# A change to a kernel

A Trainium2 kernel in Tile. Each change is traced through the code before it is run; then its result is given, and at the end why.

## The inputs

From the reference program:

~~~python
kernel_name = 'mk_xattn_ffn_d4_seqx_r4_9437e5'
~~~

The reference program's inputs, by name, type and shape:

~~~text
x: float32 [16, 256, 256]
ctx_1024: float32 [16, 256, 256]
mask_BxS2_ik0: int32 [16, 256]
L0_xattn_Wq: float32 [256, 256]
L0_xattn_Wk: float32 [256, 256]
L0_xattn_Wv: float32 [256, 256]
L0_ffn_Wg: float32 [8, 256]
L0_ffn_ln_scale: float32 [8, 256]
L0_ffn_ln_bias: float32 [8, 256]
L0_ffn_W1: float32 [8, 256, 64]
L0_ffn_b1: float32 [8, 64]
L0_ffn_W2: float32 [8, 64, 256]
L0_ffn_b2: float32 [8, 256]
L1_xattn_w_q: float32 [256, 256]
L1_xattn_w_kv: float32 [256, 512]
L1_xattn_w_proj: float32 [256, 256]
L1_xattn_b_proj: float32 [256]
L1_xattn_g_x: float32 [256]
L1_xattn_b_x: float32 [256]
L1_xattn_g_kv: float32 [256]
L1_xattn_b_kv: float32 [256]
L1_ffn_Wg: float32 [256, 16]
L1_ffn_W1: float32 [16, 256, 1024]
L1_ffn_A1: float32 [16, 256, 16]
L1_ffn_B1: float32 [16, 16, 1024]
L1_ffn_W2: float32 [16, 1024, 256]
L1_ffn_A2: float32 [16, 1024, 16]
L1_ffn_B2: float32 [16, 16, 256]
L2_xattn_Wq: float32 [256, 256]
L2_xattn_bq: float32 [256]
L2_xattn_Wk: float32 [256, 256]
L2_xattn_bk: float32 [256]
L2_xattn_Wv: float32 [256, 256]
L2_xattn_bv: float32 [256]
L2_xattn_Wo: float32 [256, 256]
L2_xattn_bo: float32 [256]
L2_ffn_ln1_w: float32 [256]
L2_ffn_c_attn_w: float32 [256, 768]
L2_ffn_c_proj_w: float32 [256, 256]
L2_ffn_ln2_w: float32 [256]
L2_ffn_router_w: float32 [256, 8]
L2_ffn_w1: float32 [256, 4096]
L2_ffn_w2: float32 [4096, 256]
L3_xattn_g1: float32 [256]
L3_xattn_b1: float32 [256]
L3_xattn_g2: float32 [256]
L3_xattn_b2: float32 [256]
L3_xattn_Wq: float32 [256, 512]
L3_xattn_Wkv: float32 [256, 1024]
L3_xattn_Wout: float32 [512, 256]
L3_xattn_bout: float32 [256]
L3_ffn_weight: float32 [256, 256]
L3_ffn_bias: float32 [256]
~~~

## The kernel

This version passes the check below. Parts that the changes do not touch are left out, as marked.

~~~python
from contextlib import ExitStack, contextmanager
import ml_dtypes
import numpy as np
import concourse.bass as bass
import concourse.tile as tile
from concourse import bass_isa, mybir
F32 = mybir.dt.float32
BF16 = mybir.dt.bfloat16
BF = ml_dtypes.bfloat16
I32 = mybir.dt.int32
U32 = mybir.dt.uint32
AF = mybir.ActivationFunctionType
# ... lines 13 to 16 left out
P = 128
B = 16
S = 256
D = 256
NI = S // P
NC = D // P
# ... lines 23 to 36 left out
class Stack:
# ... lines 38 to 48 left out
    def side(self, n=10**6, keep=0):
        for _ in range(min(n, len(self.sides) - keep)):
            self.sides.pop(0)()
    def side_sums(self):
        if self.ps_side is not None:
            return self.tile(self.ps_side, [P, 2, S], "side")
        pool, tag = self.ps_spare
        return self.tile(pool, [P, 2, NI, S], tag)[:, 0]
    def name(self, what):
        self.uid += 1
        return f"{what}_{self.uid}"
    @contextmanager
    def psum(self, big, out, one):
        with ExitStack() as ctx:
            pool = lambda name, bufs: ctx.enter_context(
                self.tc.tile_pool(name=self.name(name), bufs=bufs, space=bass.MemoryType.PSUM)
# ... lines 65 to 67 left out
    def tile(self, pool, shape, tag, dtype=F32):
        return pool.tile(shape, dtype, tag=tag, name=self.name(tag))
# ... lines 70 to 98 left out
    def loaded(self, key, shape, dtype=F32):
        t = self.tile(self.keep, shape, key, dtype)
        self.nc.scalar.dma_start(t, self.a[key])
        return t
    def load_rows(self, first, behind):
        nc = self.nc
        for b in range(first, behind):
            t = self.tile(self.keep, [P, NI, D], f"x{b}")
            nc.sync.dma_start(t, self.a["x"][b].rearrange("(i p) d -> p i d", p=P))
            self.x.append(t)
    def context(self, pool, b):
        t = self.tile(pool, [P, NI, D], "ctx")
        self.nc.sync.dma_start(t, self.a["ctx_1024"][b].rearrange("(i p) d -> p i d", p=P))
        return t
    def column(self, pool, key, n):
        t = self.tile(pool, [P, n], key)
        self.nc.sync.dma_start(t, self.a[key])
        return t
    def row(self, pool, key, n=D):
        t = self.tile(pool, [1, n], key)
        self.nc.sync.dma_start(t, self.a[key])
        return t
    def row_all(self, pool, key, n=D):
        t = self.tile(pool, [P, n], key)
        self.nc.sync.dma_start(t, self.a[key].partition_broadcast(P))
        return t
    def matrix(self, pool, src, tag, n):
        t = self.tile(pool, [P, src.shape[0] // P, n], tag)
        self.nc.sync.dma_start(t, src.rearrange("(c p) n -> p c n", p=P))
        return t
    def mean_var(self, pool, src, tag):
# ... lines 130 to 132 left out
        for i in range(NI):
            nc.vector.bn_stats(st[:, i, :], src[:, i, :])
# ... lines 135 to 147 left out
    def centred(self, pool, src, mv, r, tag):
        t = self.tile(pool, [P, NI, D], tag)
        self.centre(t, src, mv, r)
        return t
    def centre(self, into, src, mv, r):
        for i in range(NI):
            self.nc.vector.tensor_scalar(
                into[:, i, :], src[:, i, :], mv[:, i, 0:1], r[:, i : i + 1], ALU.subtract, ALU.mult
            )
    def transposed(self, src, dst, scale=None, shift=None, ps=None):
# ... lines 158 to 160 left out
        for c in range(NC):
            for i in range(NI):
                nc.tensor.transpose(
                    ps[:, c, i * P : (i + 1) * P], src[:, i, c * P : (c + 1) * P], self.ident
# ... lines 165 to 215 left out
    def attention16(self, plan, *, after=None, **how):
# ... lines 217 to 219 left out
        with ExitStack() as ctx:
            pool = lambda name, bufs: ctx.enter_context(
                tc.tile_pool(name=self.name(name), bufs=bufs, reuse_waits="tile")
            )
            self.att1, self.att, self.att3 = pool("a1", 1), pool("a2", 2), pool("a3", 3)
# ... lines 225 to 229 left out
            with tc.manual_schedule(engines=ALL):
# ... lines 231 to 239 left out
                at = lambda b: work[b] if 0 <= b < B else None
                lags = [lag for step in plan for _, lag in step]
                for it in range(-max(lags), B - min(lags)):
                    if self.ready and self.ready.asked <= it + 4 < B:
                        self.fetches += self.ready.fetched(it + 4)
                    for s in range(8):
                        self.scores(at(it), at(it + 1), s)
# ... lines 247 to 251 left out
                        for piece, lag in plan[s]:
                            if piece == "chores":
                                for _ in range(min(3, len(self.chores)) if it >= 0 else 0):
                                    self.chores.pop(0)()
                            elif at(it + lag):
                                getattr(self, "do_" + piece.rstrip("0123"))(at(it + lag), *map(int, piece[len(piece.rstrip("0123")):]))
                        if at(it + 1) or at(it - 2):
                            for jobs in [self.fetches or self.puts] + ([self.puts] if s in (1, 3) else []):
                                if jobs:
                                    if at(it + 1):
                                        self.in_step(at(it + 1), s)
# ... lines 263 to 289 left out
    def do_results(self, w):
        if self.ready:
            if "results" not in w:
                w["results"] = self.ready.combine(w["b"])
            for _ in range(3):
# ... lines 295 to 313 left out
    def do_q(self, w, t=None):
# ... lines 315 to 320 left out
        ps = self.half(w, "psq", how["wq"], w["xT"], t)
# ... lines 322 to 334 left out
    def do_k(self, w, t):
        nc, how = self.nc, self.how
        ps = self.half(w, "psk", how["wk"], w["cT"], t)
# ... lines 338 to 344 left out
    def half(self, w, key, m, src, t):
        if t == 0:
            w[key] = self.tile(self.ps_1, [P, 2, S], "ps1")
        for c in range(NC):
            self.nc.tensor.matmul(
                w[key][:, t, :], m[:, c, t * P : (t + 1) * P], src[:, c, :], start=c == 0, stop=c == NC - 1
            )
        return w[key]
    def half_of_rows(self, w, key, src, m, i):
        if i == 0:
            w[key] = self.tile(self.ps_1, [P, NI, D], "ps1")
        for c in range(NC):
            self.nc.tensor.matmul(
                w[key][:, i, :], src[:, c, i * P : (i + 1) * P], m[:, c, :], start=c == 0, stop=c == NC - 1
            )
        return w[key]
    def do_v(self, w, i):
        nc, how = self.nc, self.how
        ps = self.half_of_rows(w, "psv", w["cT"], how["wv"], i)
# ... lines 364 to 367 left out
        into, part = v[:, :, :, 0:16], heads(ps)
        if how.get("relu"):
            nc.scalar.activation(into, part, AF.Relu)
        else:
            nc.scalar.copy(into, part)
    def scores(self, we, wm, s):
        nc, causal, masked, scale = self.nc, self.is_causal, self.masked, self.how["scale"]
        t, e, jj = s // 4, s // 2 % 2, s % 2
        rows = lambda j: slice(32 * j, 32 * j + (32 if e else 16))
        group = lambda j: slice(32 * j, 32 * j + 32)
# ... lines 378 to 381 left out
        for i in range(NI):
            at = slice(i * P, (i + 1) * P)
            for u in range(2):
                if we:
# ... lines 386 to 388 left out
                    nc.tensor.matmul(
                        pe[:, u, i, lo:S], k[rows(j), t, at], q[rows(j), t, lo:S], start=True, stop=False
                    )
                if wm:
# ... lines 393 to 395 left out
                    nc.tensor.matmul(
                        pm[:, u, i, 0:hi], q[rows(j), t, at], k[rows(j), t, 0:hi], start=True,
                        stop=not (causal or masked),
                    )
                if we:
                    j = 2 * jj + u
                    sel = self.sel[:, e, :] if not masked else we["fill"][:, e, at]
# ... lines 403 to 411 left out
            if wm and causal:
                for g in range(4):
                    for u in range(2):
                        rows_of = group(2 * (1 - jj) + u)
                        nc.tensor.matmul(
                            pm[:, u, i, at], self.parts[rows_of, g], self.causal[rows_of, g], start=False, stop=g == 3
# ... lines 418 to 433 left out
        if wm:
            into = wm["max"][:, t, :, 2 * (1 - jj) : 2 * (1 - jj) + 2, e, 0].rearrange("p i u -> p u i")
            if causal:
                for i in range(NI):
                    nc.vector.tensor_reduce(
                        into[:, :, i], pm[:, :, i, 0 : (i + 1) * P], AX.X, ALU.max, negate=True
                    )
            else:
                nc.vector.tensor_reduce(into, pm, AX.X, ALU.max, negate=True)
# ... lines 443 to 453 left out
        ps = self.tile(self.ps_1, [P, S], "ps1", BF16)
# ... lines 455 to 477 left out
    def do_quotients(self, w, t):
        nc = self.nc
        if t == 0:
            w["o"] = self.tile(self.att1, [P, NI, D], "o")
        ps = self.tile(self.ps_1, [P, NI, 2, P], "ps1")
# ... lines 483 to 485 left out
        ps = ps.rearrange("p i e (j r) -> p i (e j) r", r=32)
# ... lines 487 to 505 left out
        ps = self.half_of_rows(w, "pso", w["oT"], self.how["wo"], i)
# ... lines 507 to 509 left out
    def weights16(self, name, out=True):
        keys = ("wq", "wk", "wv") + (("wo",) if out else ())
        return {k: self.matrix(self.aw, self.a[name + k], k, D) for k in keys}
# ... lines 513 to 522 left out
    def attention64(self, *, after, **how):
        nc, tc = self.nc, self.tc
        self.how, self.after = how, after
        plan = [[(p[:-2], int(p[-2:])) for p in step.split()] for step in self.PLAN64]
        with ExitStack() as ctx:
            pool = lambda name, bufs, **kw: ctx.enter_context(
                tc.tile_pool(name=self.name(name), bufs=bufs, reuse_waits="tile", **kw)
            )
            space = dict(space=bass.MemoryType.PSUM)
            self.att1, self.att, self.pTs = pool("a1", 1), pool("a2", 2), pool("a4", 4)
            self.ps_m, self.ps_t, self.ps_1 = pool("ps_m", 2, **space), pool("ps_t", 1, **space), pool("ps_1", 3, **space)
            with tc.manual_schedule(engines=ALL):
                work = [{"b": b, "P": {}, "PT": {}, "oT": None} for b in range(B)]
                at = lambda b: work[b] if 0 <= b < B else None
                self.ps_spare, self.v_free = (self.ps_m, "psm"), (2,)
                self.ready.standing(self.att1)
                for it in range(-3, B + 3):
                    if self.ready.asked <= it + 3 < B:
                        self.fetches += self.ready.fetched(it + 3)
                    for s in range(8):
                        self.side(2 if it < 0 else 10**6)
                        for piece, lag in plan[s]:
                            name = piece.rstrip("0123")
                            if piece == "chores":
                                for _ in range(min(3, len(self.chores))):
# ... lines 548 to 551 left out
                            elif at(it + lag):
                                getattr(self, name + "64")(at(it + lag), *map(int, piece[len(name) :]))
# ... lines 554 to 569 left out
    def results64(self, w):
        if "results" not in w:
            w["results"] = self.ready.combine(w["b"])
        for _ in range(2):
# ... lines 574 to 584 left out
    def half64(self, m, src, t):
        ps = self.tile(self.ps_1, [P, 2, S], "ps1")
        for u in range(2):
            for c in range(NC):
                self.nc.tensor.matmul(
                    ps[:, u, :], m[:, c, (2 * t + u) * P : (2 * t + u + 1) * P], src[:, c, :],
# ... lines 591 to 598 left out
    def scores64(self, w, t):
        q, k = w["q"], w["k"]
        pm = w["pm", t] = self.tile(self.ps_m, [P, 2, NI, S], "psm")
        for i in range(NI):
            for u in range(2):
                rows = slice(HD * u, HD * u + HD)
# ... lines 605 to 610 left out
        p, pm = self.tile(self.pTs, [P, 2, NI, S], "P"), w.pop(("pm", t))
# ... lines 612 to 628 left out
        ps = self.tile(self.ps_t, [P, NI, S], "pst")
# ... lines 630 to 646 left out
    def p64(self, w, i):
        nc, xs, wo = self.nc, self.x[w["b"]][:, i, :], self.how["wo"]
        ps = self.tile(self.ps_1, [P, D], "ps1")
# ... lines 650 to 652 left out
    def weights64(self, pool):
        return {k: self.tile(pool, [P, 4 if k == "wo" else NC, D if k == "wo" else HN * HD], k) for k in ("wq", "wk", "wv", "wo")}
# ... lines 655 to 658 left out
    def layer0(self):
        nc, tc, a = self.nc, self.tc, self.a
        with ExitStack() as ctx:
            own = ctx.enter_context(tc.tile_pool(name="l0", bufs=1))
            w = self.weights16("L0_", out=False)
            r = Routed(self, own, e=8, k=1, run=8, hidden=64, gate="L0_wg", tag="L0")
            t = {}
            def weights(one):
                t["w1"] = self.tile(one, [P, NC, 8, 64], "w1")
                for c in range(NC):
                    nc.sync.dma_start(t["w1"][:, c], a["L0_w1"][:, c * P : (c + 1) * P, :].rearrange("e p h -> p e h"))
                for key in ("ls", "lb"):
                    t[key] = self.tile(one, [P, NC, 8], key)
                    nc.sync.dma_start(t[key], a["L0_" + key].rearrange("(c p) e -> p c e", p=P))
                t["b1"] = self.tile(one, [64, 8], "b1")
                nc.sync.dma_start(t["b1"], a["L0_b1"])
                nc.sync.dma_start(r.w2[0:64], a["L0_w2"].rearrange("e h d -> h e d"))
                nc.sync.dma_start(r.w2[64:65], a["L0_b2"])
            def scaled(one):
                both = self.tile(one, [P, 8, NC * 64 + 1], "w1b")
                nc.vector.memset(both, 0.0)
                for c in range(NC):
                    nc.vector.tensor_tensor(
                        both[:, :, c * 64 : (c + 1) * 64], t["w1"][:, c], bcast(t["ls"][:, c], 2, 64), ALU.mult
                    )
                ps = self.tile(self.ps_1, [64, 8], "ps1")
                for e in range(8):
                    for c in range(NC):
                        nc.tensor.matmul(
                            ps[:, e : e + 1], t["w1"][:, c, e, :], t["lb"][:, c, e : e + 1],
                            start=c == 0, stop=c == NC - 1,
                        )
                nc.vector.tensor_tensor(both[0:64, :, NC * 64], ps, t["b1"], ALU.add)
                nc.sync.dma_start(r.w1.rearrange("(e p) n -> p e n", p=P), both)
            def after(b, rows):
                mv = self.mean_var(self.att, rows, "i")
                rs = self.rstd(self.att, mv, "i", True)
                yield
                xn = self.centred(self.att, rows, mv, rs, "rn")
                yield
                yield from r.route(self.att, b, xn)
            self.begin1()
            with tc.tile_pool(name="l0w", bufs=1) as one:
                load = lambda first: lambda: self.load_rows(first, min(first + 4, B))
                clear, *zeros = r.clear(one)
                self.chores += [load(4), r.constants, clear, r.begin, lambda: weights(one), load(8)]
                self.chores += [load(12), self.load1, *zeros]
                for n, fill in enumerate(self.ahead1.fills()):
                    self.chores.insert(8 + 2 * n, fill)
                self.chores.insert(10, lambda: scaled(one))
                self.attention16("L0", relu=True, scale=0.25, after=after, later=self.ahead1, rows=lambda: self.load_rows(1, 4), **w)
            self.next_weights = {k: self.matrix(self.aw, a["L1_" + k], k, D) for k in ("wq", "wo")}
            with self.low_rank1():
                r.experts(AF.Gelu, head=(14, 10), each=1, keep=10, sides=True)
    def begin1(self):
        self.held1 = ExitStack()
        self.right = lambda name, bufs, held=self.held1: held.enter_context(
            self.tc.tile_pool(name=name, bufs=bufs, side="right")
        )
        one, a = self.right("l1a", 1), self.a
        w = {k: self.tile(one, [P, NC, D], k) for k in ("wk", "wv")}
        scale, shift = self.tile(one, [P, 2], "gkv"), self.tile(one, [P, 2], "bkv")
        def load1():
            for k in ("wk", "wv"):
                self.nc.sync.dma_start(w[k], a["L1_" + k].rearrange("(c p) n -> p c n", p=P))
            self.nc.sync.dma_start(scale, a["L1_gkv"])
            self.nc.sync.dma_start(shift, a["L1_bkv"])
        self.load1 = load1
        self.ahead1 = Ahead(self, self.right, "L1", **w, norm=True, scale=scale, shift=shift, masked=True)
    @contextmanager
    def low_rank1(self):
        nc, a = self.nc, self.a
        own = self.right("l1", 1)
        r = self.routed1 = Routed(self, own, e=16, k=4, run=4, hidden=1024, gate="L1_wg", tag="L1")
        with ExitStack() as held:
            lora = self.right("lora", 3, held)
            def load(e):
                def go():
                    nc.sync.dma_start(r.w2[:, e], a["L1_w2"][e].rearrange("(f p) d -> p f d", p=P))
                return go
            def low_rank(e, half):
# ... lines 740 to 770 stand in the diff
            pieces.insert(6, r.begin)
            sums = [low_rank(e, half) for e in range(4) for half in range(2)]
            self.sides += [sums[0][0], sums[1][0]]
            for n, (_, first, second) in enumerate(sums):
                if n % 2 == 0:
                    self.sides.append(load(n // 2))
                self.sides += [*pieces[:2], *(read for read, *_ in sums[n + 2 : n + 3]), first, second]
                del pieces[:2]
            self.sides += pieces
            yield
    def layer1(self):
        r, w = self.routed1, self.next_weights
        with self.held1:
            self.held2 = ExitStack()
            pool = lambda name, bufs: self.held2.enter_context(self.tc.tile_pool(name=name, bufs=bufs))
            one = pool("l2x", 1)
            kv = {k: self.matrix(self.aw, self.a["L2_" + k], k, D) for k in ("wk", "wv")}
            self.ahead2 = Ahead(
                self, pool, "L2", **kv, k_add=self.column(one, "L2_bk", 2), v_add=self.row_all(one, "L2_bv")
            )
            with self.tc.tile_pool(name="l1x", bufs=1) as own:
                col = lambda key: self.column(own, key, 2)
                def after(b, rows):
                    mv = self.mean_var(self.att, rows, "i")
                    rs = self.rstd(self.att, mv, "i")
                    yield
                    xn = self.centred(self.att, rows, mv, rs, "rn")
                    yield
                    yield from r.route(self.att, b, xn)
                self.attention16(
                    "L1", scale=0.25, q_twice=True, q_scale=col("L1_gx"), q_shift=col("L1_bx"), masked=True,
                    o_add=self.row_all(own, "L1_bo"), after=after, ahead=self.ahead1, later=self.ahead2, **w,
                )
            w = self.next_weights = {k: self.matrix(self.aw, self.a["L2_" + k], k, D) for k in ("wq", "wo")}
            r.experts(AF.Gelu_apprx_tanh, head=(8, 4), sides=True)
    def layer2_attention(self):
        w = self.next_weights
        with self.held2, self.tc.tile_pool(name="l2a", bufs=1) as own:
            self.attention16(
                "L2", scale=0.25, q_add=self.column(own, "L2_bq", 2), o_add=self.row_all(own, "L2_bo"),
                ahead=self.ahead2, banks=(3, 1, 1), **w,
            )
    def layer2_ffn(self, loads, w3):
        nc, tc, a = self.nc, self.tc, self.a
        with ExitStack() as ctx:
            own = ctx.enter_context(tc.tile_pool(name="l2", bufs=1))
            w = self.weights16("L2f_")
            ln1 = self.column(own, "L2f_ln1", 2)
            r = Routed(
                self, own, e=8, k=2, run=8, hidden=512, gate="L2f_wg", tag="L2", scale=self.column(own, "L2f_ln2", 2),
                w1=a["L2f_w1"],
            )
            def load(e):
                def go():
                    at = slice(e * 512, e * 512 + 512)
                    nc.sync.dma_start(r.w2[:, e], a["L2f_w2"][at, :].rearrange("(f p) d -> p f d", p=P))
                return go
            self.chores += [r.constants, *(load(e) for e in range(3)), r.begin, *(load(e) for e in range(3, 8)), *loads]
            def after(b, rows):
                mv = self.mean_var(self.att, rows, "i")
                rs = self.rstd(self.att, mv, "i")
                yield
                xn = self.centred(self.att, rows, mv, rs, "rn")
                nc.gpsimd.tensor_tensor(self.x[b], self.x[b], rows, ALU.add)
                yield
                yield from r.route(self.att, b, xn)
            self.held3 = ExitStack()
            pool = lambda name, bufs: self.held3.enter_context(self.tc.tile_pool(name=name, bufs=bufs, side="right"))
            one = pool("l3x", 1)
            col = lambda key: self.column(one, key, 2)
            self.ahead3 = Ahead(
                self, pool, "L3", wk=w3["wk"], wv=w3["wv"], norm=True, scale=col("L3_g2"), shift=col("L3_b2"),
            )
            self.attention16(
                "L2f", own=True, causal=True, scale=0.25, q_twice=True, q_scale=ln1, inner=True, after=after,
                later=self.ahead3, **w
            )
            r.experts(AF.Gelu, head=(12, 7), each=1, keep=24, sides=True)
    def layer3_attention(self, w):
        nc, a = self.nc, self.a
        with self.held3, self.tc.tile_pool(name="l3", bufs=1) as own:
            col = lambda key: self.column(own, key, 2)
# ... lines 853 to 869 left out
    def fp8_scale(self, pool, sums, amax, tag):
        nc = self.nc
        row = self.tile(sums, [P, 2, S], "ps1")[0:1, 0, 0:P]
# ... lines 873 to 880 left out
    def fp8_rounded(self, pool, src, s, s20, dst, n):
        nc = self.nc
        t, big = self.tile(pool, [P, NC, n], "t8"), self.tile(pool, [P, NC, n], "big8")
        nc.scalar.activation(big, src, AF.Copy, scale=s20)
        nc.scalar.activation(t, src, AF.Copy, scale=s)
# ... lines 886 to 890 left out
    def layer3(self, out, w):
        nc, tc = self.nc, self.tc
        with ExitStack() as ctx:
# ... lines 894 to 896 left out
            wt, bias = self.tile(one, [P, NC, D], "w"), self.tile(one, [3, D], "bias")
# ... lines 898 to 900 left out
            wq = self.tile(one, [P, NC, D], "wq8", BF16)
            def scaled(sums, values, tag):
                n = values.shape[-1]
                ps = self.tile(sums, [P, 2, S], "ps1")[:, 0, 0:n]
# ... lines 905 to 911 left out
            def rounded():
# ... lines 913 to 919 left out
                self.fp8_rounded(one, wt, both[:, 0:1], both[:, 1:2], wq, D)
# ... lines 921 to 925 left out
            sums, ps_1 = (ctx.enter_context(tc.tile_pool(name=n, bufs=b, **space)) for n, b in (("pss", 2), ("psq", 4)))
            with tc.manual_schedule(engines=ALL):
                x_max = self.tile(one, [P, 1], "x_max")
                nc.vector.tensor_reduce(x_max, self.x_maxes, AX.X, ALU.max)
                s, inv = self.fp8_scale(one, sums, x_max, "x")
# ... lines 931 to 935 left out
                three = scaled(sums, three, "x")
                nc.vector.tensor_scalar(bias, bias, three[0:3, 0:1], ws[0:3, 0:1], ALU.mult, ALU.mult)
                bias3 = self.tile(one, [3, D], "bias3", BF16)
                for n in range(3):
                    part = self.tile(one, [3, D], f"part{n}", BF16)
# ... lines 941 to 943 left out
                    at = self.ident[0:3, n : n + 1]
                    if n == 0:
                        nc.vector.tensor_scalar(bias3, part, at, None, ALU.mult)
                    else:
                        nc.vector.scalar_tensor_tensor(bias3, part, at, bias3, ALU.mult, ALU.add)
# ... lines 949 to 953 left out
                for b in range(B):
                    ps = self.tile(ps_1, [P, NI, D], "psq")
# ... lines 956 to 963 left out
                    o = self.tile(two, [P, NI, D], "o16", BF16)
# ... lines 965 to 967 left out
    def run(self, out):
        self.load_rows(0, 1)
        self.constants()
        self.sent = self.tile(self.dram, [8 * Routed.region, D], "sent")
        self.results = self.tile(self.dram, [Routed.most * P, D], "results")
# ... lines 973 to 975 left out
        with self.tc.tile_pool(name="l3w", bufs=1) as pool:
# ... lines 977 to 979 left out
class Ahead:
    def __init__(self, stack, pool, name, *, wk, wv, norm=False, scale=None, shift=None, k_add=None, v_add=None, masked=False):
        s = self.s = stack
        self.one, self.two, self.four = (pool(what, n) for what, n in (("ahead1", 1), ("ahead2", 2), ("ahead4", 4 if norm else 3)))
# ... lines 984 to 1046 left out
    def turn(self, w):
        w["cT"] = self.s.tile(self.two, [P, NC, S], "cT")
        self.s.transposed(w["ctx"], w["cT"], self.scale, self.shift, self.s.side_sums())
    def keys(self, w, h):
# ... lines 1051 to 1054 left out
        ps = s.side_sums()
# ... lines 1056 to 1070 left out
    def values(self, w):
        s, nc = self.s, self.s.nc
        ps = s.side_sums()
# ... lines 1074 to 1080 left out
        into, part = v[:, :, :, 0:16], heads(ps)
        if self.v_add is not None:
            nc.vector.tensor_tensor(into, part, heads(bcast(self.v_add, 1, NI)), ALU.add)
        else:
            nc.scalar.copy(into, part)
        (nc.scalar if self.v_add is None else nc.sync).dma_start(self.v[w["b"]], v)
    def values64(self, w, i):
        s, nc = self.s, self.s.nc
        v = w["v"] = w.get("v", s.vs[s.v_free[w["b"] % len(s.v_free)]].rearrange("p i h d -> p i (h d)"))
        ps = s.side_sums().rearrange("p u n -> p (u n)")
# ... lines 1091 to 1095 left out
class Routed:
    rows = B * S
    region = rows + P
    most = 132
    def __init__(self, stack, pool, *, e, k, run, hidden, gate, tag, scale=None, w1=None):
# ... lines 1101 to 1106 left out
        self.tiles = self.rows * k * run // e // P + (run - 1 if self.by_choice else 0)
# ... lines 1108 to 1115 left out
        if self.small:
            self.w2 = tile([hidden + 1, run, D], "rw2")
        else:
            self.w2 = tile([P, run, self.nf, D], "rw2")
        self.wg = tile([P, NC, e], "rwg")
        self.c, self.todo = {}, [(self.wg, s.a[gate].rearrange("(c p) e -> p c e", p=P))]
        def load(key, shape, dtype=F32, part=None):
            t = self.c[key] = tile(shape, key, dtype)
            src = s.a[f"{key}_{tag}"] if f"{key}_{tag}" in s.a else s.a[key]
            self.todo.append((t, src if part is None else src[:, 0:part]))
# ... lines 1126 to 1142 left out
    def constants(self):
        for t, src in self.todo:
            self.nc.sync.dma_start(t, src)
    def begin(self):
        self.nc.vector.tensor_copy(self.next, self.c["c_base"])
    def clear(self, pool):
        z = self.s.tile(pool, [P, 4, D], "zeros")
        into = self.s.results.rearrange("(p r) d -> p r d", p=P)
# ... lines 1151 to 1154 left out
        def some(r):
            return lambda: [self.nc.sync.dma_start(into[:, r + n : r + n + 4, :], z) for n in (0, 4) if r + n < self.most]
        return [first, *(some(r) for r in range(0, self.most, 8))]
    def route(self, pool, b, xn):
# ... lines 1159 to 1188 left out
        here = slice(NI * b, NI * (b + 1))
# ... lines 1190 to 1195 left out
        ps = s.tile(s.ps_1, [P, 3, run], "ps1")
# ... lines 1197 to 1216 left out
        def put(i, j):
            def go():
# ... lines 1219 to 1223 left out
                if self.scatters:
                    s.tc.declare_no_dep(go, group=self.group, reason="each row has a place of its own")
# ... lines 1226 to 1246 left out
    def ends(self, pool):
# ... lines 1248 to 1250 left out
        rows, whole = tile([P, run], "rows"), tile([P, run], "whole", I32)
# ... lines 1252 to 1256 left out
        sums, end = tile([P, run, run], "sums"), tile([P, run], "end")
        tt(sums, bcast(n, 1, run), c["c_upto"], ALU.mult)
        nc.vector.tensor_reduce(end, sums, AX.X, ALU.add)
# ... lines 1260 to 1269 left out
        expert, before, most = tile("expert"), tile("before"), tile("most")
# ... lines 1271 to 1285 left out
    def indices(self, pool, rows, n, end):
# ... lines 1287 to 1289 left out
        shift, edge, more = tile([P, run], "shift"), tile([P, run], "edge"), tile([P, run], "more")
# ... lines 1291 to 1302 left out
        if self.by_choice:
            def of(x, tag):
# ... lines 1305 to 1309 left out
            shift = of(shift, "of_shift")
            yield
            edge = of(edge, "of_edge")
            yield
            more = of(more, "of_more")
# ... lines 1315 to 1319 left out
        at = tile(list(pos.shape), "at")
        tt(at, pos, edge, ALU.is_ge)
        tt(at, at, more, ALU.mult)
        yield
        tt(at, at, shift, ALU.add)
        tt(at, at, pos, ALU.add)
        nc.vector.tensor_copy(index, at)
        yield
    def experts(self, func, head=(0, 0), each=0, keep=0, sides=False):
        s, nc, tc, a = self.s, self.nc, self.s.tc, self.s.a
        run, hidden = self.run, self.hidden
        w2 = self.w2.rearrange("p e d -> p (e d)") if self.small else self.w2.rearrange("p e f d -> p (e f d)")
        unit = hidden if self.small else NC * hidden
        eng = mybir.EngineType
        why = "worked out from counts of rows, which bound it"
# ... lines 1335 to 1338 left out
        with ExitStack() as ctx:
# ... lines 1340 to 1352 left out
            both = s.tile(one, [P, 3], "both")
# ... lines 1354 to 1369 left out
            def registers(t):
                if t % 8 == 0:
                    at = slice(t, min(t + 8, P))
                    _, r = nc.values_load_multi_w_load_instructions(
                        regs[:, 0, at], engines=[eng.SP], min_val=0, max_val=far,
                        skip_runtime_bounds_check_because=why,
                    )
                    _, p = nc.values_load_multi_w_load_instructions(
                        regs[:, 1, at], engines=[eng.PE], min_val=0, max_val=most,
                        skip_runtime_bounds_check_because=why,
                    )
                    _, w = nc.values_load_multi_w_load_instructions(
                        regs[:, 2, at], engines=[eng.SP], min_val=0, max_val=w1_most,
# ... lines 1383 to 1386 left out
            def load(start):
                x = s.tile(eight, [P, D], "ex")
                go = nc.sync.dma_start(x, self.sent[bass.ds(start, P), :]).ins
                for put in self.scatters:
                    tc.add_manual_dep(go, put.name, DATA, reason="rows of any scatter")
                return x
            def load_w1(at):
                ws = []
                for g in range(self.groups):
                    ws.append(s.tile(w1s, [P, self.w1.shape[-1]], "ew1"))
                    nc.sync.dma_start(ws[-1], self.w1[bass.ds(at + g * P, P), :])
# ... lines 1398 to 1408 left out
            def hiddens(t, ws, xT):
# ... lines 1410 to 1419 left out
                for g, w in enumerate(ws):
                    ph = s.tile(ps, [P, 4, P], "psh")
                    for f in range(4):
                        for c in range(NC):
                            at = c * self.wide + f * P
                            nc.tensor.matmul(
                                ph[:, f, :], w[:, at : at + P], xT[:, c, :], start=c == 0, stop=c == NC - 1
# ... lines 1427 to 1429 left out
            def result(into, place, hT):
                py = s.tile(ps1, [P, D], "psy")
                if self.small:
                    nc.tensor.matmul(py, hT, w2[:, bass.ds(place * 4, D)], start=True, stop=True)
                else:
                    for f in range(self.nf):
                        nc.tensor.matmul(
                            py, hT[:, f, :], w2[:, bass.ds(place + f * D, D)], start=f == 0, stop=f == self.nf - 1
                        )
                y = s.tile(four, [P, D], "ey")
                nc.scalar.copy(y, py)
                nc.scalar.dma_start(self.results[into, :], y)
# ... lines 1442 to 1453 left out
            for t in range(many):
# ... lines 1455 to 1471 left out
                result(slice(t * P, (t + 1) * P), places[t], hT.pop(t))
# ... lines 1473 to 1478 left out
            with tc.If(more > many):
# ... lines 1480 to 1487 left out
                nc.vector.tensor_scalar(late[:, 1, :], expert, float(unit), None, ALU.mult)
                nc.vector.tensor_scalar(late[:, 2, :], expert, float(w1_unit), None, ALU.mult)
                with tc.For_i(0, left, 1) as t:
                    start = nc.values_load(late[:, 0, bass.ds(t, 1)], engines=[eng.SP], max_val=far, **limits)
                    place = nc.values_load(late[:, 1, bass.ds(t, 1)], engines=[eng.PE], max_val=most, **limits)
                    at = nc.values_load(late[:, 2, bass.ds(t, 1)], engines=[eng.SP], max_val=w1_most, **limits)
                    result(bass.ds((t + many) * P, P), place, hiddens(0, load_w1(at), turned(load(start))))
            s.ready = self
    def standing(self, pool):
        self.turns = []
        for u in range(2):
            y = self.s.tile(pool, [P, NI, self.slots, D], f"fetched{u}")
            if not self.by_choice:
                self.nc.vector.memset(y, 0.0)
            self.turns.append(y)
        for b in range(self.asked):
            for go in self.fetched(b):
                go()
    def fetched(self, b):
        def fetch(i, j):
            return lambda: self.nc.gpsimd.indirect_dma_start(
                out=self.turns[b % 2][:, i, j, :], out_offset=None, in_=self.results,
                in_offset=bass.IndirectOffsetOnAxis(ap=self.index[:, NI * b + i, j : j + 1], axis=0),
                bounds_check=self.all_tiles * P - 1, oob_is_err=False,
            )
        return [fetch(i, j) for i in range(NI) for j in range(self.slots)]
    def combine(self, b):
        nc, y, xs = self.nc, self.turns[b % 2], self.s.x[b]
        if self.k == 1:
            yield nc.vector.tensor_tensor(xs, y[:, :, 0, :], xs, ALU.add)
            return
        for i in range(NI):
            for j in range(self.slots):
                yield nc.vector.scalar_tensor_tensor(
                    xs[:, i, :], y[:, i, j, :], self.gates[:, NI * b + i, j : j + 1], xs[:, i, :],
                    ALU.mult, ALU.add,
                )
def split(w):
    w = w.reshape(*w.shape[:-1], 2, 2, 4, 16)
    return np.swapaxes(w, -3, -2).reshape(*w.shape[:-4], 256)
def columns(v):
    return np.ascontiguousarray(v.reshape(-1, P).T)
def laid_out(i):
    i = {k: np.asarray(v) for k, v in i.items()}
    a = {k: i[k] for k in ("x", "ctx_1024", "mask_BxS2_ik0")}
    place = np.arange(P) % 32
    a["c_ident"] = np.eye(P, dtype=np.float32)
    a["c_ident_b"] = a["c_ident"].astype(BF)
    a["c_odd"] = (place >= 16).astype(np.float32)[:, None]
    a["c_sel_col"] = np.stack([(place // 3 == e).astype(np.float32) for e in range(2)], 1)
    a["c_sel_max"] = np.repeat(a["c_sel_col"][:, :, None], P, 2).astype(BF)
    is_fill = (place >= FILL_ROW) & (place < FILL_ROW + 3)
    a["c_fill_ones"] = np.repeat(is_fill[:, None], P, 1).astype(BF)
    fill, col = 4.0 * MASK_FILL, np.zeros(P, np.float32)
    for n in range(3):
        part = float(np.float32(fill).astype(BF))
        col[place == FILL_ROW + n] = part
        fill -= part
    a["c_fill_col"] = col[:, None]
    above = np.arange(P)[None, :] > np.arange(P)[:, None]
    parts = lambda m: np.tile(m.reshape(4, 32, P).swapaxes(0, 1), (4, 1, 1)).astype(BF)
    a["c_parts"], a["c_causal"] = parts(np.eye(P)), parts(np.where(above, CAUSAL_FILL, 0.0))
    every = lambda x: np.broadcast_to(np.asarray(x, np.float32), (P, *np.shape(x)))
    for tag, (e, k, run) in {"L0": (8, 1, 8), "L1": (16, 4, 4), "L2": (8, 2, 8)}.items():
        a[f"c_below_{tag}"] = every(np.tril(np.ones((run, run)), -1))
        a[f"c_upto_{tag}"] = every(np.tril(np.ones((run, run))))
    a["c_before"] = np.triu(np.ones((P, P)), 1).astype(BF)
    a["c_ones_b"] = np.ones((P, P), BF)
    a["c_jk"] = every(np.arange(2))
    a["c_base"] = every(np.arange(8) * Routed.region)
    a["c_p"] = np.arange(P, dtype=np.float32)[:, None]
    a["c_tile_no"] = np.arange(Routed.most, dtype=np.float32)[None]
    a["L0_wq"], a["L0_wk"] = split(i["L0_xattn_Wq"].T), split(i["L0_xattn_Wk"].T)
    a["L0_wv"] = i["L0_xattn_Wv"].T
    a["L0_wg"], a["L0_ls"], a["L0_lb"] = i["L0_ffn_Wg"].T, i["L0_ffn_ln_scale"].T, i["L0_ffn_ln_bias"].T
    a["L0_w1"], a["L0_b1"] = i["L0_ffn_W1"], i["L0_ffn_b1"].T
    a["L0_w2"], a["L0_b2"] = i["L0_ffn_W2"], i["L0_ffn_b2"][None]
    a["L1_wq"], a["L1_wk"] = split(i["L1_xattn_w_q"]), split(i["L1_xattn_w_kv"][:, :D])
    a["L1_wv"], a["L1_wo"] = i["L1_xattn_w_kv"][:, D:], i["L1_xattn_w_proj"]
    a["L1_bo"] = i["L1_xattn_b_proj"]
# ... lines 1568 to 1575 stand in the diff
    a["L2_bv"], a["L2_bo"] = i["L2_xattn_bv"], i["L2_xattn_bo"]
    qkv = i["L2_ffn_c_attn_w"]
    a["L2f_wq"], a["L2f_wk"], a["L2f_wv"] = split(qkv[:, :D]), split(qkv[:, D : 2 * D]), qkv[:, 2 * D :]
    a["L2f_wo"] = i["L2_ffn_c_proj_w"]
    a["L2f_ln1"], a["L2f_ln2"] = columns(i["L2_ffn_ln1_w"]), columns(i["L2_ffn_ln2_w"])
    a["L2f_wg"], a["L2f_w2"] = i["L2_ffn_router_w"], i["L2_ffn_w2"]
    a["L2f_w1"] = i["L2_ffn_w1"].reshape(NC, P, 8, 512).transpose(2, 1, 0, 3).reshape(8 * P, NC * 512)
    a["L3_wq"], a["L3_wk"] = i["L3_xattn_Wq"], i["L3_xattn_Wkv"][:, :512]
    a["L3_wv"], a["L3_wo"] = i["L3_xattn_Wkv"][:, 512:], i["L3_xattn_Wout"]
    for k in ("g1", "b1", "g2", "b2"):
        a["L3_" + k] = columns(i["L3_xattn_" + k])
    a["L3_bo"] = i["L3_xattn_bout"][None]
    a["L3_w"], a["L3_bias"] = i["L3_ffn_weight"].T, i["L3_ffn_bias"][None]
    return {k: np.ascontiguousarray(v) for k, v in a.items()}
def kernel(**inputs):
    import concourse.bacc as bacc
    from concourse.bass_utils import run_bass_kernel_spmd
    nc = bacc.Bacc("TRN2", target_bir_lowering=False, num_devices=1)
    arrays = {f"in_{k}": v for k, v in laid_out(inputs).items()}
    aps = {
        k[3:]: nc.dram_tensor(k, v.shape, mybir.dt.from_np(v.dtype), kind="ExternalInput").ap()
        for k, v in arrays.items()
    }
    out = nc.dram_tensor("out", (B, S, D), F32, kind="ExternalOutput").ap()
    with tile.TileContext(nc) as tc, ExitStack() as ctx:
        Stack(ctx, tc, aps).run(out)
    r = run_bass_kernel_spmd(nc, [arrays], core_ids=[0])
    return r.results[0]["out"]
~~~

## The check

Each version is built for the chip and then run in the instruction-level simulator with its race detector on. The run must end, and the outputs must be finite and agree with the reference within bounds. A version can fail by a data race, a semaphore race, a deadlock, NaN or inf, wrong values, a read of memory that it has not written, or a refusal by the build. The simulator fills memory that was never written with NaN and refuses most reads of bytes that still belong to an earlier tile. Tile gives a tile its slot at its first write; tiles of one tag take their slots in the order in which the code first writes them, while other ready work may be reordered; a deadlock over slots is found when the kernel is built.

## Change 1, to the kernel above

~~~diff
--- before.py
+++ after.py
@@ -740,31 +740,28 @@
                 at = slice(half * 512, half * 512 + 512)
                 t = {}
                 def read():
-                    for key, n, src in (
-                        ("a1", D, a["L1_a1t"][e]), ("b1", 512, a["L1_b1"][e, :, at]),
-                        ("a2", 512, a["L1_a2t"][e, :, at]), ("b2", D, a["L1_b2"][e]),
-                    ):
-                        t[key] = self.tile(lora, [16, n], key)
-                        nc.sync.dma_start(t[key], src)
+                    low = t["low"] = self.tile(lora, [P, 2, P + D], "low")
+                    nc.sync.dma_start(low, a["L1_low"][2 * e + half])
                     t["w1"] = self.tile(lora, [P, NC, 512], "w1")
                     nc.sync.dma_start(t["w1"], a["L1_w1"][e, :, at].rearrange("(c p) f -> p c f", p=P))
+                def products(low, sums):
+                    for n in (0, 2, 1, 3):
+                        rows = slice(32 * n, 32 * n + 16)
+                        nc.tensor.matmul(sums[n], low[rows, 0:P], low[rows, P : P + D], start=True, stop=True)
                 def first():
+                    ps = [self.side_sums() for _ in range(NC)]
+                    products(t["low"][:, 0, :], [ps[n // 2][:, n % 2, :] for n in range(4)])
                     for c in range(NC):
-                        ps = self.side_sums().rearrange("p u n -> p (u n)")
-                        nc.tensor.matmul(ps, t["a1"][:, c * P : (c + 1) * P], t["b1"], start=True, stop=True)
                         into = t["w1"][:, c, :]
-                        nc.vector.tensor_tensor(into, ps, into, ALU.add)
+                        nc.vector.tensor_tensor(into, ps[c].rearrange("p u n -> p (u n)"), into, ALU.add)
                     row = (2 * e + half) * P
                     nc.sync.dma_start(r.w1[row : row + P, :], t["w1"].rearrange("p c f -> p (c f)"))
                 def second():
-                    for f in range(0, 4, 2):
-                        ps = self.side_sums()
-                        for u in range(2):
-                            nc.tensor.matmul(
-                                ps[:, u, :], t["a2"][:, (f + u) * P : (f + u + 1) * P], t["b2"], start=True, stop=True
-                            )
-                        into = r.w2[:, e, 4 * half + f : 4 * half + f + 2, :]
-                        nc.vector.tensor_tensor(into, ps, into, ALU.add)
+                    ps = [self.side_sums() for _ in range(2)]
+                    products(t["low"][:, 1, :], [ps[n // 2][:, n % 2, :] for n in range(4)])
+                    for u in range(2):
+                        into = r.w2[:, e, 4 * half + 2 * u : 4 * half + 2 * u + 2, :]
+                        nc.vector.tensor_tensor(into, ps[u], into, ALU.add)
                 return read, first, second
             r.constants()
             pieces, self.sides = self.sides, []
@@ -1568,8 +1565,16 @@
     for k in ("g_x", "b_x", "g_kv", "b_kv"):
         a["L1_" + k.replace("_", "")] = columns(i["L1_xattn_" + k])
     a["L1_wg"], a["L1_w1"], a["L1_w2"] = i["L1_ffn_Wg"], i["L1_ffn_W1"][:4], i["L1_ffn_W2"][:4]
-    a["L1_a1t"], a["L1_b1"] = i["L1_ffn_A1"][:4].transpose(0, 2, 1), i["L1_ffn_B1"][:4]
-    a["L1_a2t"], a["L1_b2"] = i["L1_ffn_A2"][:4].transpose(0, 2, 1), i["L1_ffn_B2"][:4]
+    low = np.zeros((4, 2, 4, 32, 2, P + D), np.float32)
+    for n in range(4):
+        for h in range(2):
+            at = slice(512 * h + 128 * n, 512 * h + 128 * n + P)
+            of = slice(512 * h + 256 * (n % 2), 512 * h + 256 * (n % 2) + D)
+            low[:, h, n, 0:16, 0, 0:P] = i["L1_ffn_A1"][:4, P * (n // 2) : P * (n // 2) + P, :].transpose(0, 2, 1)
+            low[:, h, n, 0:16, 0, P:] = i["L1_ffn_B1"][:4, :, of]
+            low[:, h, n, 0:16, 1, 0:P] = i["L1_ffn_A2"][:4, at, :].transpose(0, 2, 1)
+            low[:, h, n, 0:16, 1, P:] = i["L1_ffn_B2"][:4]
+    a["L1_low"] = low.reshape(8, P, 2, P + D)
     a["L2_wq"], a["L2_wk"] = split(i["L2_xattn_Wq"]), split(i["L2_xattn_Wk"])
     a["L2_wv"], a["L2_wo"] = i["L2_xattn_Wv"], i["L2_xattn_Wo"]
     a["L2_bq"], a["L2_bk"] = columns(split(i["L2_xattn_bq"])), columns(split(i["L2_xattn_bk"]))
~~~

### Trace

1. The diff, hunk by hunk.
- `read`: four `[16, n]` tiles (tags `a1`, `b1`, `a2`, `b2`) become one tile `low`, `[P, 2, P + D]` = `[128, 2, 384]` fp32, in pool `lora` (3 slots), filled by one DMA from `a["L1_low"][2 * e + half]`.
- New `products`: four matmuls in the order n = 0, 2, 1, 3, with operands on partitions `32n : 32n + 16`, each `start=True, stop=True`.
- `first`: takes both `side_sums()` tiles before any matmul; each `[128, 512]` output becomes two `[128, 256]` halves.
- `second`: likewise two `side_sums()` tiles at once, then two adds into `r.w2`.
- `laid_out`: four keys removed, `L1_low` built as `(4, 2, 4, 32, 2, 384)` and reshaped to `(8, 128, 2, 384)`.

2. Layout and first reads. After the reshape, index 0 is `2 * e + h` and the partition is `32 * n + r`. Index 0 (e = 0, half 0), 3 (e = 1, half 1) and 7 (e = 3, half 1) lie within 8. The DMA writes all 128 partitions, with zeros in rows 16 to 31 of each group, so the matmuls read only written bytes. The removed keys were read only in the old `read` among the printed lines. `low` takes 3072 bytes per partition per slot; the old four took 1024 + 2048 + 2048 + 1024 = 6144. SBUF use falls.

3. Values in `first`. Group n holds A1 rows `128 * (n // 2)` onward, transposed, and B1 columns `of`. For h = 1:
- n = 0: c = 0, columns 512:768, into `ps[0][:, 0, :]`.
- n = 1: c = 0, columns 768:1024, into `ps[0][:, 1, :]`.
- n = 2: c = 1, columns 512:768, into `ps[1][:, 0, :]`.
- n = 3: c = 1, columns 768:1024, into `ps[1][:, 1, :]`.

`ps[c]` read as `p (u n)` is therefore A1[c] times B1[:, 512:1024], the old product. For h = 0 the columns shift down by 512 with the same match.

4. Values in `second`. Group n holds A2 rows `512h + 128n` onward and the whole B2. Its output goes to `ps[n // 2][:, n % 2, :]`, and `ps[u]` is added to `r.w2[:, e, 4 * half + 2u : 4 * half + 2u + 2, :]`. So chunk n lands at f = `4 * half + n`; for half 1, n = 3 that is f = 7 with A2 rows 896:1024. This equals the old `f + u` indexing.

5. Operand legality. Both operands of matmul n start at partition 0, 32, 64 or 96 of SBUF, and the output starts at PSUM partition 0. The Trainium skill, "TensorE: Matmul & The Clock Gate", gives the row tile position as the start partition of both operands, at 0/32/64/96. Contraction 16, 128 output partitions and 256 fp32 columns fit within one bank. Each add has one PSUM input. All are legal.

6. Slots. Can two `side_sums()` tiles be live together? `products` writes `ps[0]` (n = 0) and then `ps[1]` (n = 2), and `ps[0]` is released only after its add, which needs n = 1. With one slot, n = 2 waits for that release. Outside a manual schedule the scheduler could issue n = 1 ahead of n = 2, since the first writes stay in order. Inside `manual_schedule` the written order would form a cycle. The number of slots of `ps_side`, or of `ps_spare` during layer 0's `experts`, is set in lines left out. The one printed assignment, `(self.ps_m, "psm")` with 2 slots, belongs to `attention64`. The printed lines neither show nor exclude a deadlock.

7. Banks. A `ps_side` tile is `[P, 2, S]` fp32, 2 × 256 × 4 = 2048 bytes, exactly one bank. The fallback takes `[:, 0]` of `[P, 2, NI, S]`, the first 2048 bytes of a 4096-byte tile, again one bank. In both cases the halves `[:, 0, :]` and `[:, 1, :]` share a bank, on all four quadrants. TensorE issue order for one call:
- n = 0: row tile 0, bank A, bytes 0:1024.
- n = 2: row tile 64, bank B, bytes 0:1024.
- n = 1: row tile 32, bank A, bytes 1024:2048.
- n = 3: row tile 96, bank B, bytes 1024:2048.

Bank A receives writes from row tiles 0 and 32, bank B from row tiles 64 and 96. In the old code every one of these matmuls read partitions 0:16, a single row tile, so the pairing is new.

8. Written-bits. The `start=True` of n = 1 clears the bits over bank A, not the data. Nothing accumulates afterwards, so the half from n = 0 stays readable. No fault arises here.

9. Does anything keep n = 0 and n = 1 apart? The Trainium skill, "PSUM — Partial Sum Buffer", states that different row tiles must not access one bank at the same time, that software has to synchronise them, and that such a pair was measured to raise the collision error. Step 5's page describes matmuls on distinct row groups running concurrently, starting about 4 ns apart, in order at start and end but overlapping. A 256-column matmul streams for over 100 ns. The intervening n = 2 uses a third row group, so it delays n = 1 by a few nanoseconds, not by a completion. The two outputs cover disjoint bytes of one tile, so there is no data dependency between them. Tile gives two TensorE instructions queue order only, which does not suffice across row tiles. `products` contains no wait. On the printed lines, n = 0 with n = 1 and n = 2 with n = 3 are unordered writes to one bank.

10. Is the order 0, 2, 1, 3 a recognised guard? The passing `scores` uses `rows(j)` with j = `2 * jj + u` and writes `pe[:, u, i, ...]`. If `pe` is `[P, 2, NI, S]`, as `pm` is in `scores64`, each u covers 2048 bytes, so each row tile has its own bank; the allocation of `pe` is left out. The causal matmuls write `pm[:, u, i, at]` from `group(2 * (1 - jj) + u)`, the row group tied to u again. The printed code thus separates row tiles by bank and gives no example of separation by one intervening matmul. Step 9 stands.

11. Remaining places. The adds read `ps[c]` after both writers through Tile's dependencies. The store to `r.w1` and the `load(e)` into `r.w2` are unchanged. `low` now lives from `read` to `second`; the side order holds at most three alive (reads 0, 1, 2 before `first` 0; read 3 after `second` 0), equal to the 3 slots.

12. Weighing. Values, layout, legality and SBUF space close. A slot deadlock would be met first, at build, but it depends on an unseen slot count. The bank conflict follows from printed lines and is present in every call of `products`, from `first` of e = 0, half 0. The main doubt is whether the race detector treats the intervening matmul on another bank as sufficient ordering. The forecast is a PSUM bank conflict between row tiles 0 and 32, reported as a data race.

Verdict before the run: it fails with a data race (chance of passing: 36 in 100).

### Result

The version failed with a data race.

~~~text
PsumBankConflict: PSUM bank conflict (core 0): PE WRITE(side_1438_6045) and the earlier PE WRITE(side_1438_6045) both use PSUM bank 4, partitions 0-31, and nothing orders them: the earlier instruction is PE instruction #3509 and engine PE is only synchronized with PE instructions through #3508. PSUM collision: two Tensor Engine matmuls from different row tiles (stationary operands at SBUF partitions 0 and 32, tiling mode 32x128) write the same PSUM bank quadrant (partitions 0-127 and 0-127) without ordering. The PE array runs different row tiles of one tiling mode concurrently; on trn2 this is NRT error 1004 (PSUM_COLLISION) at 4 or more fp32 columns per matmul and silently wrong sums at 1-2 columns.
Prior Instruction I-6047 :  PE Matmult wait:S[Activation_49]>=305 out=[dt.float32@side_1438_6045_set:[[512, 128], [1, 256]]] in=[dt.float32@low_1426_6007_set+128:[[768, 16], [1, 256]], dt.float32@low_1426_6007_set:[[768, 16], [1, 128]]] start_tensor_calc=True stop_tensor_calc=True tile_size=(32, 128) tile_position=(0, 0) 
Current Instruction I-6049 :  PE Matmult out=[dt.float32@side_1438_6045_set+256:[[512, 128], [1, 256]]] in=[dt.float32@low_1426_6007_set+24704:[[768, 16], [1, 256]], dt.float32@low_1426_6007_set+24576:[[768, 16], [1, 128]]] start_tensor_calc=True stop_tensor_calc=True tile_size=(32, 128) tile_position=(32, 0)  update:S[PE_49]+=3
~~~

## Trying a fix

Step 9 already found this fault. I-6047 is the n = 0 matmul of `products` at row tile 0, I-6049 is n = 1 at row tile 32. Both write `side_1438_6045`, bank 4, at offsets 0 and 256, with nothing ordering them. The fix here gives each bank in a call of `products` a single row tile.

~~~diff
--- before.py
+++ after.py
@@ -741,5 +741,5 @@
                 t = {}
                 def read():
-                    low = t["low"] = self.tile(lora, [P, 2, P + D], "low")
+                    low = t["low"] = self.tile(lora, [64, 4, P + D], "low")
                     nc.sync.dma_start(low, a["L1_low"][2 * e + half])
                     t["w1"] = self.tile(lora, [P, NC, 512], "w1")
@@ -747,9 +747,9 @@
                 def products(low, sums):
                     for n in (0, 2, 1, 3):
-                        rows = slice(32 * n, 32 * n + 16)
-                        nc.tensor.matmul(sums[n], low[rows, 0:P], low[rows, P : P + D], start=True, stop=True)
+                        rows, u = slice(32 * (n // 2), 32 * (n // 2) + 16), n % 2
+                        nc.tensor.matmul(sums[n], low[rows, u, 0:P], low[rows, u, P : P + D], start=True, stop=True)
                 def first():
                     ps = [self.side_sums() for _ in range(NC)]
-                    products(t["low"][:, 0, :], [ps[n // 2][:, n % 2, :] for n in range(4)])
+                    products(t["low"][:, 0:2, :], [ps[n // 2][:, n % 2, :] for n in range(4)])
                     for c in range(NC):
                         into = t["w1"][:, c, :]
@@ -759,5 +759,5 @@
                 def second():
                     ps = [self.side_sums() for _ in range(2)]
-                    products(t["low"][:, 1, :], [ps[n // 2][:, n % 2, :] for n in range(4)])
+                    products(t["low"][:, 2:4, :], [ps[n // 2][:, n % 2, :] for n in range(4)])
                     for u in range(2):
                         into = r.w2[:, e, 4 * half + 2 * u : 4 * half + 2 * u + 2, :]
@@ -1566,14 +1566,14 @@
         a["L1_" + k.replace("_", "")] = columns(i["L1_xattn_" + k])
     a["L1_wg"], a["L1_w1"], a["L1_w2"] = i["L1_ffn_Wg"], i["L1_ffn_W1"][:4], i["L1_ffn_W2"][:4]
-    low = np.zeros((4, 2, 4, 32, 2, P + D), np.float32)
+    low = np.zeros((4, 2, 2, 32, 2, 2, P + D), np.float32)
     for n in range(4):
         for h in range(2):
             at = slice(512 * h + 128 * n, 512 * h + 128 * n + P)
             of = slice(512 * h + 256 * (n % 2), 512 * h + 256 * (n % 2) + D)
-            low[:, h, n, 0:16, 0, 0:P] = i["L1_ffn_A1"][:4, P * (n // 2) : P * (n // 2) + P, :].transpose(0, 2, 1)
-            low[:, h, n, 0:16, 0, P:] = i["L1_ffn_B1"][:4, :, of]
-            low[:, h, n, 0:16, 1, 0:P] = i["L1_ffn_A2"][:4, at, :].transpose(0, 2, 1)
-            low[:, h, n, 0:16, 1, P:] = i["L1_ffn_B2"][:4]
-    a["L1_low"] = low.reshape(8, P, 2, P + D)
+            low[:, h, n // 2, 0:16, 0, n % 2, 0:P] = i["L1_ffn_A1"][:4, P * (n // 2) : P * (n // 2) + P, :].transpose(0, 2, 1)
+            low[:, h, n // 2, 0:16, 0, n % 2, P:] = i["L1_ffn_B1"][:4, :, of]
+            low[:, h, n // 2, 0:16, 1, n % 2, 0:P] = i["L1_ffn_A2"][:4, at, :].transpose(0, 2, 1)
+            low[:, h, n // 2, 0:16, 1, n % 2, P:] = i["L1_ffn_B2"][:4]
+    a["L1_low"] = low.reshape(8, 64, 4, P + D)
     a["L2_wq"], a["L2_wk"] = split(i["L2_xattn_Wq"]), split(i["L2_xattn_Wk"])
     a["L2_wv"], a["L2_wo"] = i["L2_xattn_Wv"], i["L2_xattn_Wo"]
~~~

Row tile 0 now writes only `ps[0]` and row tile 32 only `ps[1]`; within a bank both matmuls share one row tile, where queue order suffices. Slot reuse waits for the add. The matmul order and slot demand stay, and that version built. `low` grows to 6144 bytes per partition per slot, equal to the four tiles it replaced, so space should fit. A mistake in the new host layout or a hidden later race remains the risk. Chance of passing: 88 in 100.

The patched version passed the check.

The run confirms that with one row tile per bank the check passes, and that `low` at 6144 bytes per partition fits; the patched version was not run on a chip. The patch cures the fault and adds no wait. It gives up two of the four row tiles, so n = 0 and n = 1 no longer sit in different ones, and the saving in SBUF that step 2 counted. No hunk was tested alone.

## Why change 1 failed

The rule is in the message and in the Trainium skill, "PSUM — Partial Sum Buffer": different row tiles must not access one bank at the same time, and software must synchronise them. By both, a chip raises error 1004 from 4 fp32 columns up; these matmuls have 256 (not run on a chip). The old code was safe because all these operands started at partition 0.

The trace in hindsight. Step 9 decided it, on the bank table of step 7. Step 6 rested on left-out slot counts; the build succeeded, and the patched version also takes both `side_sums()` tiles at once, so that deadlock does not arise. Step 10 assumed the shape of `pe`, whose allocation is left out. The doubt of step 12 is settled: the intervening matmul on another bank does not count as ordering. The message does not name the pair n = 2, n = 3, nor say whether the call was the first `first`; that both pairs conflict follows from the code, and that the call was the first one remains likely.

To carry over. When a change moves matmul operands to different row tiles, list the PSUM bank that each matmul writes and check that no quadrant of a bank is written from two row tiles of one tiling mode without a wait or an explicit drain. Disjoint columns, or one matmul to another bank in between, do not separate them.
